# A change to a kernel

A Trainium2 kernel in raw Bass. Each change is traced through the code before it is run; then its result is given, and at the end why.

## The inputs

The reference program's inputs, by name, type and shape:

~~~text
x: float32 [1, 2048, 256]
cond_1024: float32 [1, 256]
ctx_1024: float32 [1, 1601, 256]
mask_BxS2_bf0: bool [1, 1601]
L0_xcond_ln1_w: float32 [512, 256]
L0_xcond_ln1_b: float32 [512]
L0_xcond_ln2_w: float32 [512, 256]
L0_xcond_ln2_b: float32 [512]
L0_xcond_ln3_w: float32 [512, 256]
L0_xcond_ln3_b: float32 [512]
L0_xcond_qkv_w: float32 [768, 256]
L0_xcond_sa_out_w: float32 [256, 256]
L0_xcond_q_w: float32 [256, 256]
L0_xcond_k_w: float32 [256, 256]
L0_xcond_v_w: float32 [256, 256]
L0_xcond_ca_out_w: float32 [256, 256]
L0_xcond_ffn_w1: float32 [1024, 256]
L0_xcond_ffn_b1: float32 [1024]
L0_xcond_ffn_w2: float32 [256, 1024]
L0_xcond_ffn_b2: float32 [256]
L1_xcond_Wq: float32 [256, 256]
L1_xcond_bq: float32 [256]
L1_xcond_Wkv: float32 [256, 512]
L1_xcond_bkv: float32 [512]
L1_xcond_Wp: float32 [256, 256]
L1_xcond_bp: float32 [256]
L1_xcond_Wss_q: float32 [256, 512]
L1_xcond_bss_q: float32 [512]
L1_xcond_Wss_kv: float32 [256, 512]
L1_xcond_bss_kv: float32 [512]
L2_xcond_ln_gamma: float32 [256]
L2_xcond_ln_beta: float32 [256]
L2_xcond_Wq: float32 [256, 256]
L2_xcond_Wk: float32 [256, 256]
L2_xcond_Wv: float32 [256, 256]
L2_xcond_router_W: float32 [768, 3]
L2_xcond_router_b: float32 [3]
L2_xcond_e_w1: float32 [3, 768, 512]
L2_xcond_e_b1: float32 [3, 512]
L2_xcond_e_w2: float32 [3, 512, 256]
L2_xcond_e_b2: float32 [3, 256]
L2_xcond_gate_w1: float32 [768, 256]
L2_xcond_gate_b1: float32 [256]
L2_xcond_gate_w2: float32 [256, 256]
L2_xcond_gate_b2: float32 [256]
L2_xcond_out_w: float32 [256, 256]
L2_xcond_out_b: float32 [256]
L3_xcond_ada_w: float32 [256, 1536]
L3_xcond_ada_b: float32 [1536]
L3_xcond_qkv_w: float32 [256, 768]
L3_xcond_qkv_b: float32 [768]
L3_xcond_sa_proj_w: float32 [256, 256]
L3_xcond_sa_proj_b: float32 [256]
L3_xcond_q_w: float32 [256, 256]
L3_xcond_q_b: float32 [256]
L3_xcond_kv_w: float32 [256, 512]
L3_xcond_kv_b: float32 [512]
L3_xcond_ca_proj_w: float32 [256, 256]
L3_xcond_ca_proj_b: float32 [256]
L3_xcond_fc1_w: float32 [256, 1024]
L3_xcond_fc1_b: float32 [1024]
L3_xcond_fc2_w: float32 [1024, 256]
L3_xcond_fc2_b: float32 [256]
~~~

## The kernel

This version passes the check below. Parts that the changes do not touch are left out, as marked.

~~~python
from contextlib import ExitStack
import concourse.bass as bass
from concourse import mybir
F32 = mybir.dt.float32
BF16 = mybir.dt.bfloat16
F32R = mybir.dt.float32r
U8 = mybir.dt.uint8
ALU = mybir.AluOpType
ACT = mybir.ActivationFunctionType
AX = mybir.AxisListType.X
P = 128
T = 2048
D = 256
NH = 16
DH = D // NH
# ... lines 16 to 18 left out
CH = 512
NCH = T // CH
KD = D // P
FF = 1024
NE = 3
RH = 512
HG = 4
NG = NH // HG
# ... lines 27 to 30 left out
HALF_ROWS = P // HALVES
HP = HG // HALVES
PAIR_ROWS = DH * len(Q_PART)
MASK_ROW = PAIR_ROWS
MAX_ROW = MASK_ROW + 1
KROWS = MAX_ROW + PARTS
QRING = 3
QT = CH // P
NU = NG * NCH
KLOAD = 16 * 2 * HALVES * len(K_PART)
LOAD = 16 * HALVES * len(Q_PART)
TURN_AFTER = 3
# ... lines 43 to 49 left out
        self.sem = sem
        self.start = CREDIT
    def at(self, n):
        return self.start + n
    def advance(self, n):
        self.start += n
# ... lines 56 to 59 left out
def setup_phase(nc, m, d):
# ... lines 61 to 63 left out
    s_st, s_rs, s_n, s_tr, s_ev, s_ones, s_d = (m.sig[n] for n in (
        "stats", "rstd", "normed", "turned", "turn_saved", "ones", "dve"))
    s_mk, s_mkd, s_const, s_out = (m.sig[n] for n in ("mask_in", "mask_step", "const_set", "stored0"))
    with ExitStack() as ctx:
# ... lines 68 to 81 left out
        rows = sb("rows", [P, 3, CH])
# ... lines 83 to 95 left out
        ps = ctx.enter_context(nc.psum_tensor("su_ps", [P, 8, CH], F32))
# ... lines 97 to 138 left out
        def _(act):
# ... lines 140 to 143 left out
            act.dma_start(ct[0:L, NC2 - 1, :], d["ctx"][(NC2 - 1) * P:NS2, :]).then_inc(s_load.sem, 16)
# ... lines 145 to 147 left out
            act.wait_ge(s_st.sem, s_st.at(1))
            nc.scalar.activation(std[:, :], var[:, :], ACT.Sqrt).then_inc(s_rs.sem, 1)
            turn = 0
            for src in range(2):
                if src == 1:
                    act.wait_ge(s_row.sem, s_row.at(1))
                    nc.scalar.copy(rows[:, 0:NROW - 1, :], ps[:, 0:NROW - 1, :]).then_inc(s_rowv.sem, 1)
                    nc.scalar.copy(rows[:, NROW - 1, 0:D], ps[:, NROW - 1, 0:D]).then_inc(s_rowv.sem, 1)
                    nc.scalar.copy(rows[0:96, NROW - 1, D:CH], ps[0:96, NROW - 1, D:CH]).then_inc(s_rowv.sem, 1)
                    act.wait_ge(s_cols.sem, s_cols.at(1))
                for t4 in range(4):
                    for k in range(KD):
# ... lines 160 to 162 left out
                        if src == 0:
                            nc.scalar.copy(dst, ps[:, 4 + turn % 4, 0:n]).then_inc(s_ev.sem, 1)
# ... lines 165 to 171 left out
        def _(dve):
# ... lines 173 to 175 left out
            for i, c in enumerate((cond, silu_cond)):
                for k in range(KD):
                    last = nc.vector.tensor_scalar(cond_bc[:, i, k, :], ones[:, :], cols(c, k), None, ALU.mult)
# ... lines 179 to 190 left out
            nc.vector.tensor_scalar(var[0:L, NC2 - 1:NC2], mv[0:L, NC2 - 1, 1:2], 1e-5, None, ALU.add
                                    ).then_inc(s_st.sem, 1)
# ... lines 193 to 195 left out
            for t in range(NC2):
                r = tile_rows(NS2, t)
                nc.vector.tensor_scalar(cn[0:r, t, :], ct[0:r, t, :], mv[0:r, t, 0:1], rstd[0:r, t:t + 1],
                                        ALU.subtract, ALU.mult).then_inc(s_n.sem, 1)
# ... lines 200 to 202 left out
            nc.vector.tensor_scalar(mask_bias[:, :], as_f[0:1, :], MASK_BIAS, None, ALU.mult).then_inc(s_mkd.sem, 1)
            nc.vector.reduce_sum(left[:, :], as_f[:, :], AX).then_inc(s_mkd.sem, 1)
            dve.wait_ge(s_mkd.sem, s_mkd.at(3))
            nc.vector.tensor_scalar(left[:, :], left[:, :], -1.0, float(NS2), ALU.mult, ALU.add
# ... lines 207 to 210 left out
            nc.vector.tensor_scalar(m.none_left[:, :], inv[:, :], 0.0, None, ALU.mult).then_inc(s_mkd.sem, 1)
# ... lines 212 to 238 left out
        def _(pe):
# ... lines 240 to 274 left out
            for b in range(NROW):
                for q in range(4):
                    r = P if 16 * b + 4 * 3 + q < NJ else 96
                    last = pe.transpose(ps[:, b, q * P:q * P + r], rows[0:r, b, q * P:(q + 1) * P],
# ... lines 279 to 286 left out
    for s, k in ((s_in, 32), (s_load, 32), (m.sig["x_in"], 16), (m.sig["x_stats"], NT), (s_w, 16 * NLOAD),
                 (s_cond, 1), (s_bc, 1), (s_row, 1),
                 (s_rowv, 3), (s_mod, 1), (s_gate, 2), (s_modv, 1), (s_cols, 1), (s_st, 1), (s_rs, 1), (s_n, NC2),
# ... lines 290 to 300 left out
def norm_phase(nc, m, hT, eps, scale, shift, loads):
    s_st, s_rs, s_rec, s_n, s_np, s_tr = (m.sig[n] for n in ("stats", "rstd", "recip", "normed", "normed_pool", "turned"))
    PER = CH // P
    with ExitStack() as ctx:
# ... lines 305 to 310 left out
        ps = ctx.enter_context(nc.psum_tensor(f"nm{m.uid}_ps", [P, NCH * KD, CH], F32))
# ... lines 312 to 317 left out
        def _(dve):
            nc.vector.tensor_scalar(var[:, :], m.x_mean_var[:, :, 1], eps, None, ALU.add).then_inc(s_st.sem, 1)
# ... lines 320 to 322 left out
            for t in range(NT):
                if t % PER < PER - 1:
                    nc.vector.tensor_scalar(xn[:, t, :], m.x[:, t, :], m.x_mean_var[:, t, 0:1], rstd[:, t:t + 1],
                                            ALU.subtract, ALU.mult).then_inc(s_n.sem, 1)
            for c in range(NCH):
# ... lines 328 to 331 left out
                else:
                    nc.vector.tensor_scalar(dst, src, cols(m.mod, scale + 1), cols(m.mod, shift + 1),
                                            ALU.mult, ALU.add)
        @block.gpsimd
        def _(pool):
            pool.wait_ge(s_rec.sem, s_rec.at(1))
            for t in range(PER - 1, NT, PER):
                nc.gpsimd.tensor_scalar(xn[:, t, :], m.x[:, t, :], m.x_mean_var[:, t, 0:1], rstd[:, t:t + 1],
                                        ALU.subtract, ALU.mult).then_inc(s_np.sem, 1)
        @block.scalar
        def _(act):
            act.wait_ge(s_st.sem, s_st.at(1))
            nc.scalar.activation(std[:, :], var[:, :], ACT.Sqrt).then_inc(s_rs.sem, 1)
            for c in range(NCH):
                act.wait_ge(s_tr.sem, s_tr.at(c * KD + 1))
                src, dst = ps[:, c * KD, :], hT[:, 0, c * CH:(c + 1) * CH]
                if scale is None:
                    nc.scalar.copy(dst, src)
# ... lines 350 to 361 left out
    for s, k in ((s_st, 1), (s_rs, 1), (s_rec, 1), (s_n, NCH * (PER - 1)), (s_np, NCH), (s_tr, NCH * KD)):
        s.advance(k)
def load_keys(m, sp, kst, f, nk, signal):
    for c, part in enumerate(K_PART):
        heads = m.k_parts[part, f * P:(f + 1) * P, 0:nk].rearrange("(g i e d) t -> e d g i t", d=DH, e=HALVES, i=HP)
        for e in range(HALVES):
            low = HALF_ROWS * e + DH * c
            for g in range(2):
                sp.dma_start(kst[low:low + DH, 2 * f + g, :, 0:nk].bitcast(F32), heads[e, :, g]).then_inc(signal.sem, 16)
def load_queries(m, sp, qst, u, signal):
    c, g = divmod(u, NG)
    for b, part in enumerate(Q_PART):
        heads = m.q_parts[part, g * HG * DH:(g + 1) * HG * DH, c * CH:(c + 1) * CH].rearrange(
            "(i e d) t -> e d i t", d=DH, e=HALVES)
        for e in range(HALVES):
            low = HALF_ROWS * e + DH * b
            sp.dma_start(qst[low:low + DH, u % QRING, :, :].bitcast(F32), heads[e]).then_inc(signal.sem, 16)
def load_constant_rows(nc, m, sp, kst, qst, nk, masked, signal):
    mask = m.mask_row if masked else m.const_rows
    for e in range(HALVES):
        low = HALF_ROWS * e
        for dst, src in ((kst[low + MASK_ROW:low + MAX_ROW, :, :, 0:nk].rearrange("r g i n -> r (g i) n"), mask[0:1, 0:nk]),
                         (qst[low + MASK_ROW:low + MAX_ROW, :, :, :].rearrange("r u i n -> r (u i) n"),
                          m.const_rows[1:2, 0:CH]),
                         (kst[low + MAX_ROW:low + KROWS, :, :, 0:nk].rearrange("r g i n -> r (g i) n"),
                          m.const_rows[1:KROWS - MASK_ROW, 0:nk])):
            rows, n = src.shape
            sp.dma_start(dst.bitcast(F32), src.unsqueeze(1).broadcast_to([rows, dst.shape[1], n])).then_inc(signal.sem, 16)
def projection_phase(nc, m, nload, feature_jobs, token_jobs, rope, operands=None):
    s_w, s_pr, s_tk, s_rot, s_rv, s_f2, s_p1, s_sp, s_d = (
# ... lines 392 to 396 left out
    with ExitStack() as ctx:
# ... lines 398 to 403 left out
        ps = ctx.enter_context(nc.psum_tensor(f"pj{m.uid}_ps", [P, 4, CH], F32))
        pr = ctx.enter_context(nc.psum_tensor(f"pj{m.uid}_pr", [P, 2, CH], F32))
# ... lines 406 to 410 left out
        def _(sp):
            if stored:
                kst, qst, nk, masked = operands
                load_constant_rows(nc, m, sp, kst, qst, nk, masked, m.sig["constants"])
                NK = -(-nk // CH)
            for f in split:
# ... lines 417 to 419 left out
                if f == NK + 1:
                    for r in range(R):
                        sp.wait_ge(s_slot[r].sem, s_slot[r].at(16 * len(range(r, NK + 1, R))))
                    load_queries(m, sp, qst, 0, m.sig["q_in0"])
                    load_keys(m, sp, kst, 0, nk, m.sig["k_in0"])
# ... lines 425 to 427 left out
        def _(pe):
            pe.wait_ge(s_w.sem, s_w.at(16 * nload))
            def rotate(f):
                n = feature_jobs[f][2]
                pe.wait_ge(s_tk.sem, s_tk.at(f + 1))
# ... lines 433 to 435 left out
            for i in range(NJ):
                pe.wait_ge(s_tk.sem, s_tk.at(i - 3))
# ... lines 438 to 450 left out
        whole = s_f2 if rope else s_tk
        def take_feature(engine, f):
# ... lines 453 to 462 left out
            if rope:
                op = nc.scalar.copy(dst, ps[:, f % 4, 0:n])
# ... lines 465 to 468 left out
            op.then_inc(s_tk.sem, 1)
        @block.vector
        def _(dve):
            dve.wait_ge(s_w.sem, s_w.at(16 * nload))
            def times_cos(f):
                n, c0 = feature_jobs[f][2], feature_jobs[f][6]
                dve.wait_ge(s_tk.sem, s_tk.at(f + 1))
# ... lines 476 to 478 left out
                nc.vector.tensor_tensor(final[:, f % R, 0:n], feat[:, f % R, 0:n], m.cos[:, c0:c0 + n], ALU.mult
                                        ).then_inc(s_d.sem, 1)
            def rotated(f):
                n, c0 = feature_jobs[f][2], feature_jobs[f][6]
                dve.wait_ge(s_rot.sem, s_rot.at(f + 1))
                nc.vector.tensor_tensor(turned[:, f % R, 0:n], pr[:, f % 2, 0:n], m.sin[:, c0:c0 + n], ALU.mult
# ... lines 485 to 499 left out
                    else:
                        take_feature(dve, i)
                if rope and 1 <= i <= NF:
                    rotated(i - 1)
                if stored and i >= lag:
                    leave_rest(i - lag)
            for i in range(NF, NJ):
                _, r, _, bias, dst = token_jobs[i - NF]
                dve.wait_ge(s_pr.sem, s_pr.at(i + 1))
                if bias is None:
                    op = nc.vector.tensor_copy(dst, ps[0:r, i % 4, 0:D])
                else:
                    op = nc.vector.tensor_tensor(dst, ps[0:r, i % 4, 0:D], bias[0:r, :], ALU.add)
                op.then_inc(s_tk.sem, 1)
        @block.scalar
        def _(act):
            def first_part(f):
                n = feature_jobs[f][2]
                act.wait_ge(whole.sem, whole.at(f + 1))
                if f >= R:
                    act.wait_ge(s_slot[f % R].sem, s_slot[f % R].at(16 * (f // R)))
                nc.scalar.copy(parts[:, f % R, 0, 0:n], final[:, f % R, 0:n]).then_inc(s_p1.sem, 1)
            lag = 2 if rope else 0
            for i in range(NF + lag):
                if rope and i < NF:
                    take_feature(act, i)
                if stored and 0 <= i - lag < NF:
                    first_part(i - lag)
    s_w.advance(16 * nload)
    for s in (s_pr, s_tk):
        s.advance(NJ)
    if rope:
        for s in (s_rot, s_rv, s_f2, s_d):
            s.advance(NF)
    if stored:
        for s in (s_p1, s_sp):
            s.advance(NF)
        for r in range(R):
            s_slot[r].advance(16 * len(range(r, NF, R)))
def piece_keys(nk):
    whole = nk // CH
    rest = nk - whole * CH
    rest += rest % 2
    return [(i * CH, CH) for i in range(whole)], (nk - rest, rest)
def max_stream(nk):
    whole, (_, rest) = piece_keys(nk)
    out, starts, turns = [], [], {}
    for u in range(NU):
        starts.append(len(out))
        pieces = []
        for i in range(HP):
            for qt in range(QT):
                pieces += [("part", u, i, qt, k, e) for k in range(len(whole)) for e in range(HALVES)]
                if rest and qt == 1:
                    pieces += [("rest", u, i, 0, len(whole), e) for e in range(HALVES)]
        for n, piece in enumerate(pieces):
            out.append(piece)
            if n == TURN_AFTER - 1 and u:
                turns[u - 1] = len(out)
                out.append(("turn", u - 1))
    turns[NU - 1] = len(out)
    out.append(("turn", NU - 1))
    return out, starts, turns
def attention_phase(nc, m, nk, masked, values, operands):
    v_src, vw, vb = values
    kst, qst = operands
    s_k = [m.sig["k_in0"], m.sig["k_in1"]]
    s_q = [m.sig[f"q_in{i}"] for i in range(QRING)]
    s_st, s_p, s_av, s_acc, s_mx, s_mt, s_nm, s_m1, s_ones, s_mo, s_mi, s_init = (
        m.sig[n] for n in ("scores_ready", "probs_ready", "av_done", "acc_saved", "max_ready", "max_taken",
                           "maxes_ready", "m_part1", "ones_set", "m_out", "m_in", "constants"))
    s_pr, s_tk, s_vb = (m.sig[n] for n in ("proj_ready", "proj_taken", "v_biased"))
    KT = -(-nk // P)
    whole, (rest_key, rest) = piece_keys(nk)
    NP = len(whole) + (rest > 0)
    items = HG * QT
    stream, starts, turns = max_stream(nk)
    LEAD = 16
    FIRST = turns[0] + LEAD - TURN_AFTER
    PER_UNIT = starts[2] - starts[1]
# ... lines 580 to 593 stand in the diff
            def spread_max(U):
                sp.wait_ge(s_mt.sem, s_mt.at(turns[U] + 1))
                sp.dma_start(m.m_scratch[U % 2].rearrange("a i q -> i a q"), mparts[:, U % 2, :, :].bitcast(F32)
                             ).then_inc(s_mo.sem, 16)
                sp.wait_ge(s_mo.sem, s_mo.at(16 * (U + 1)))
                for e in range(HALVES):
                    low = HALF_ROWS * e + MAX_ROW
                    sp.dma_start(qst[low:low + PARTS, U % QRING, :, :].bitcast(F32),
                                 m.m_scratch[U % 2, :, e * HP * QT:(e + 1) * HP * QT, :].rearrange(
                                     "a (h i) q -> a h (i q)", h=HP)).then_inc(s_mi.sem, 16)
            load_keys(m, sp, kst, 1, nk, s_k[1])
            for u in range(1, QRING):
                load_queries(m, sp, qst, u, s_q[u % QRING])
# ... lines 607 to 623 stand in the diff
                    c, g = divmod(u, NG)
                    rows = slice(HALF_ROWS * e, HALF_ROWS * e + MAX_ROW)
                    if n == starts[u]:
                        pe.wait_ge(s_q[u % QRING].sem, s_q[u % QRING].at(LOAD * (u // QRING + 1)))
# ... lines 628 to 653 stand in the diff
                    last = pe.matmul(acc[32 * j:32 * j + 2 * DH, :], vst[0:r, s, g * HG + j, :],
# ... lines 655 to 664 stand in the diff
            t = 0
            for n in range(FIRST):
                take_piece(n)
                if n % 3 == 2 and t < KT:
                    project_v(t)
                    t += 1
            assert t == KT
            pe.wait_ge(s_tk.sem, s_tk.at(KT))
# ... lines 673 to 679 stand in the diff
                if s == 0:
                    pe.wait_ge(s_mi.sem, s_mi.at(32 * (U + 1)))
                for pair in range(HP):
                    other = 1
                    if n < end:
# ... lines 685 to 692 stand in the diff
                if G:
                    weigh(G - 1)
            weigh(NU * KT - 1)
        @block.scalar
        def _(act):
            def save_acc(U):
                c, g = divmod(U, NG)
                act.wait_ge(s_av.sem, s_av.at((U + 1) * KT))
                nc.scalar.copy(m.attn[:, g * T + c * CH:g * T + (c + 1) * CH], acc[:, :]).then_inc(s_acc.sem, 1)
# ... lines 702 to 717 stand in the diff
            save_acc(NU - 1)
        @block.vector
        def _(dve):
            for n in range(len(stream)):
                what, u, *at = stream[n]
                if what == "turn":
# ... lines 724 to 733 stand in the diff
                i, qt, part, e = at
                if n == starts[u]:
# ... lines 736 to 746 stand in the diff
                    nc.vector.reduce_max(mmax[:, u % 2, :, :], mpart[:, u % 2, :, :, :], AX).then_inc(s_nm.sem, 1)
        @block.gpsimd
        def _(pool):
            nc.gpsimd.memset(vst[:, :, :, DH:2 * DH], 1.0).then_inc(s_ones.sem, 1)
            if vb is not None:
                for t in range(KT):
                    r = tile_rows(nk, t)
                    pool.wait_ge(s_tk.sem, s_tk.at(t + 1))
                    nc.gpsimd.tensor_tensor(vst[0:r, t, :, 0:DH], vst[0:r, t, :, 0:DH],
                                            vb[0:r, :].rearrange("p (h e) -> p h e", e=DH), ALU.add
                                            ).then_inc(s_vb.sem, 1)
    for s in s_k:
# ... lines 759 to 766 stand in the diff
    for s in (s_mx, s_mt):
        s.advance(len(stream))
    s_init.advance(NCONST)
    s_ones.advance(1)
    s_mo.advance(16 * NU)
    s_mi.advance(32 * NU)
    s_pr.advance(KT)
    s_tk.advance(KT)
    if vb is not None:
        s_vb.advance(KT)
def output_phase(nc, m, weight, bias, gate, extra=None):
    s_w, s_o, s_rd, s_a, s_at, s_as, s_y, s_x, s_wf, s_xb = (
        m.sig[n] for n in ("weights", "o_turned", "recip", "normalised", "a_turned", "a_saved", "y_ready",
                           "x_added", "w_folded", "x_biased"))
    nload = 1 + (bias is not None)
    with ExitStack() as ctx:
        m.uid += 1
        sb = lambda n, s, t=F32: ctx.enter_context(nc.sbuf_tensor(f"op{m.uid}_" + n, s, t))
        w = sb("w", [P, KD, D])
        bb = sb("bb", [P, D])
        rd = sb("rd", [P, 2, NH])
        a = sb("a", [P, 2, NH, DH])
        aT = sb("aT", [P, 2, KD, P])
        po = ctx.enter_context(nc.psum_tensor(f"op{m.uid}_po", [P, 2, CH], F32))
        pt = ctx.enter_context(nc.psum_tensor(f"op{m.uid}_pt", [P, 2, CH], F32))
        py = ctx.enter_context(nc.psum_tensor(f"op{m.uid}_py", [P, 2, CH], F32))
        block = ctx.enter_context(nc.Block())
        @block.sync
        def _(sp):
            sp.dma_start(w[:, :, :], weight.rearrange("(k p) n -> p k n", p=P)).then_inc(s_w.sem, 16)
            if bias is not None:
                sp.dma_start(bb[:, :], bias.partition_broadcast(P)).then_inc(s_w.sem, 16)
        @block.gpsimd
        def _(pool):
            pool.wait_ge(s_w.sem, s_w.at(16 * nload))
            if gate is not None:
                for k in range(KD):
                    last = nc.gpsimd.tensor_tensor(w[:, k, :], w[:, k, :], m.gates[:, gate, :], ALU.mult)
                last.then_inc(s_wf.sem, 1)
                nc.gpsimd.tensor_tensor(bb[:, :], bb[:, :], m.gates[:, gate, :], ALU.mult).then_inc(s_wf.sem, 1)
                pool.wait_ge(s_wf.sem, s_wf.at(2))
            if extra is not None:
                nc.gpsimd.tensor_scalar(bb[:, :], bb[:, :], extra[:, :], None, ALU.add).then_inc(s_wf.sem, 1)
                pool.wait_ge(s_wf.sem, s_wf.at(1))
            if bias is not None:
                for t in range(NT):
                    nc.gpsimd.tensor_tensor(m.x[:, t, :], m.x[:, t, :], bb[:, :], ALU.add).then_inc(s_xb.sem, 1)
        @block.tensor
        def _(pe):
            def open_heads(t):
                pe.wait_ge(s_a.sem, s_a.at(t - 1))
                for g in range(NG):
                    last = pe.transpose(po[:, t % 2, g * P:(g + 1) * P],
                                        m.attn[:, g * T + t * P:g * T + (t + 1) * P], m.ident[:, :])
                last.then_inc(s_o.sem, 1)
            def turn_back(t):
                pe.wait_ge(s_a.sem, s_a.at(t + 1))
                pe.wait_ge(s_as.sem, s_as.at(t - 1))
                for k in range(KD):
                    last = pe.transpose(pt[:, t % 2, k * P:(k + 1) * P],
                                        a[:, t % 2, k * (NH // KD):(k + 1) * (NH // KD), :].rearrange(
                                            "p h e -> p (h e)"), m.ident[:, :])
                last.then_inc(s_at.sem, 1)
            def project(t):
                pe.wait_ge(s_as.sem, s_as.at(t + 1))
                pe.wait_ge(s_x.sem, s_x.at(t - 1))
                for k in range(KD):
                    last = pe.matmul(py[:, t % 2, 0:D], aT[:, t % 2, k, :], w[:, k, :],
                                     start=(k == 0), stop=(k == KD - 1))
                last.then_inc(s_y.sem, 1)
            for t in range(NT + 2):
                if t < NT:
                    open_heads(t)
                if 1 <= t <= NT:
                    turn_back(t - 1)
                if t == 2:
                    pe.wait_ge(s_w.sem, s_w.at(16 * nload))
                    if gate is not None:
                        pe.wait_ge(s_wf.sem, s_wf.at(2))
                if t >= 2:
                    project(t - 2)
        @block.scalar
        def _(act):
            for t in range(NT):
                act.wait_ge(s_at.sem, s_at.at(t + 1))
                act.wait_ge(s_y.sem, s_y.at(t - 1))
                nc.scalar.copy(aT[:, t % 2, :, :].rearrange("p k n -> p (k n)"), pt[:, t % 2, 0:D]
                               ).then_inc(s_as.sem, 1)
        @block.vector
        def _(dve):
            for t in range(NT + 2):
                if t < NT:
                    heads = po[:, t % 2, :].rearrange("p (h e) -> p h e", e=2 * DH)
                    dve.wait_ge(s_o.sem, s_o.at(t + 1))
                    nc.vector.reciprocal(rd[:, t % 2, :], heads[:, :, DH]).then_inc(s_rd.sem, 1)
                    dve.wait_ge(s_rd.sem, s_rd.at(t + 1))
                    dve.wait_ge(s_at.sem, s_at.at(t - 1))
                    nc.vector.tensor_tensor(a[:, t % 2, :, :], heads[:, :, 0:DH],
                                            rd[:, t % 2, :].unsqueeze(2).broadcast_to([P, NH, DH]), ALU.mult
# ... lines 866 to 886 left out
def ffn_phase(nc, m, hT, norm, w1, b1_col, w2, b2, gate, out):
# ... lines 888 to 898 left out
    with ExitStack() as ctx:
# ... lines 900 to 913 left out
        pu = ctx.enter_context(nc.psum_tensor(f"ff{m.uid}_pu", [P, RU, CH], F32))
        py = ctx.enter_context(nc.psum_tensor(f"ff{m.uid}_py", [P, 2, PER, D], F32))
# ... lines 916 to 927 left out
        def _(pool):
            pool.wait_ge(s_w.sem, s_w.at(48))
            if gate is not None:
                for k in range(NF):
                    last = nc.gpsimd.tensor_tensor(w2s[:, k, :], w2s[:, k, :], m.gates[:, gate, :], ALU.mult)
                last.then_inc(s_wf.sem, 1)
                nc.gpsimd.tensor_tensor(bb[:, :], bb[:, :], m.gates[:, gate, :], ALU.mult).then_inc(s_wf.sem, 1)
# ... lines 935 to 972 left out
        def _(act):
            def cut_w2(b):
                if gate is not None:
                    act.wait_ge(s_wf.sem, s_wf.at(1))
                nc.scalar.copy(w2_block(w2r[0], b), w2_block(w2s, b)).then_inc(s_w2h.sem, 1)
            act.wait_ge(s_w.sem, s_w.at(48))
            for b in range(WB):
                nc.scalar.copy(w1_block(w1r[0], b), w1_block(w1s, b)).then_inc(s_w1h.sem, 1)
            for i in range(NI + 1):
# ... lines 982 to 989 left out
                if i >= 1:
                    act.wait_ge(s_g.sem, s_g.at(i))
                    act.wait_ge(s_ud.sem, s_ud.at(i - RG))
                    nc.scalar.copy(hr[0][:, (i - 1) % RG, :], hid[:, (i - 1) % RG, :]).then_inc(s_hh.sem, 1)
# ... lines 994 to 1048 left out
def evidence_phase(nc, m, qT, kT, evT):
# ... lines 1050 to 1055 left out
    with ExitStack() as ctx:
        m.uid += 1
        sb = lambda n, s, t=F32: ctx.enter_context(nc.sbuf_tensor(f"ev{m.uid}_" + n, s, t))
        probs = sb("probs", [P, 2, NS2])
# ... lines 1060 to 1064 left out
        ps = ctx.enter_context(nc.psum_tensor(f"ev{m.uid}_ps", [P, 4, CH], F32))
        pt = ctx.enter_context(nc.psum_tensor(f"ev{m.uid}_pt", [P, 2, CH], F32))
        po = ctx.enter_context(nc.psum_tensor(f"ev{m.uid}_po", [P, 2, CH], F32))
# ... lines 1068 to 1070 left out
        def _(pe):
            def score(t):
                pe.wait_ge(s_e.sem, s_e.at(t))
                for b in range(4):
                    n = min(CH, NS2 - b * CH)
                    for k in range(KD):
                        last = pe.matmul(ps[:, b, 0:n], qT[:, k, t * P:(t + 1) * P], kT[:, k, b * CH:b * CH + n],
                                         start=(k == 0), stop=(k == KD - 1))
                last.then_inc(s_sc.sem, 1)
            def turn(t):
                pe.wait_ge(s_pn.sem, s_pn.at(t + 1))
                for g, (a, b) in enumerate(GROUPS):
                    i = t * NGR + g
                    pe.wait_ge(s_ts.sem, s_ts.at(i - 1))
                    for kt in range(a, b):
                        r = tile_rows(NS2, kt)
                        last = pe.transpose(pt[0:r, i % 2, (kt - a) * P:(kt - a + 1) * P],
                                            probs[:, t % 2, kt * P:kt * P + r], m.ident[:, :])
# ... lines 1089 to 1100 left out
            for t in range(NT + 5):
                if t < NT:
                    score(t)
# ... lines 1104 to 1108 left out
        def _(dve):
# ... lines 1110 to 1112 left out
            for t in range(NT + 6):
                if t >= 8 and t % 4 < KD:
                    save(t // 4 - 2, t % 4)
                if t < NT:
                    dve.wait_ge(s_sc.sem, s_sc.at(t + 1))
                    nc.vector.reduce_max(cols(mx, t), allkeys, AX).then_inc(s_mx.sem, 1)
                    dve.wait_ge(s_mx.sem, s_mx.at(t + 1))
                    nc.vector.tensor_scalar(cols(nb, t), cols(mx, t), -SC, None, ALU.mult).then_inc(s_nb.sem, 1)
# ... lines 1121 to 1123 left out
                    nc.vector.tensor_scalar(probs[:, t % 2, :], probs[:, t % 2, :], cols(rden, t), None, ALU.mult
                                            ).then_inc(s_pn.sem, 1)
        @block.scalar
        def _(act):
            def save_turned(t):
                for g, (a, b) in enumerate(GROUPS):
# ... lines 1130 to 1134 left out
                    nc.scalar.copy(probsT[0:r, (t // 4) % 2, a:b, (t % 4) * P:(t % 4 + 1) * P],
                                   pt[0:r, i % 2, 0:(b - a) * P].rearrange("p (a b) -> p a b", b=P)
                                   ).then_inc(s_ts.sem, 1)
            for t in range(NT + 1):
                if t < NT:
                    act.wait_ge(s_nb.sem, s_nb.at(t + 1))
                    act.wait_ge(s_tr.sem, s_tr.at(NGR * (t - 1)) if t else s_tr.at(0))
                    nc.scalar.activation(probs[:, t % 2, :], allkeys, ACT.Exp, bias=cols(nb, t), scale=SC,
# ... lines 1143 to 1151 left out
def fold_phase(nc, m, d, w2o, b2o, loads):
    s_w, s_pr, s_tk, s_o, s_bc = (m.sig[n] for n in ("weights", "proj_ready", "proj_taken", "ones", "cond_bc"))
    RT = RH // P
    with ExitStack() as ctx:
# ... lines 1156 to 1163 left out
        ps = ctx.enter_context(nc.psum_tensor(f"fo{m.uid}_ps", [P, 4, CH], F32))
# ... lines 1165 to 1178 left out
        def _(pe):
            pe.wait_ge(s_w.sem, s_w.at(96))
            pe.wait_ge(s_bc.sem, s_bc.at(1))
            for i in range(NE * (RT + 1)):
                e, r = divmod(i, RT + 1)
                pe.wait_ge(s_tk.sem, s_tk.at(i - 3))
# ... lines 1185 to 1189 left out
        def _(dve):
            dve.wait_ge(s_w.sem, s_w.at(96))
            dve.wait_ge(s_o.sem, s_o.at(1))
            for e in range(NE):
                for k in range(KD):
                    last = nc.vector.tensor_scalar(b2bc[:, e, k, :], ones[:, :], b2[:, e, k:k + 1], None, ALU.mult)
            last.then_inc(s_bc.sem, 1)
            for i in range(NE * (RT + 1)):
                e, r = divmod(i, RT + 1)
                dve.wait_ge(s_pr.sem, s_pr.at(i + 1))
                if r < RT:
                    nc.vector.tensor_copy(w2o[:, e, r, :], ps[:, i % 4, 0:D]).then_inc(s_tk.sem, 1)
                else:
                    nc.vector.tensor_tensor(b2o[:, e, :], ps[:, i % 4, 0:D], ob[:, :], ALU.add).then_inc(s_tk.sem, 1)
# ... lines 1204 to 1206 left out
    for s in (s_pr, s_tk):
# ... lines 1208 to 1219 left out
def expert_phase(nc, m, nxT, evT, weights, nload, w2o, b2o):
# ... lines 1221 to 1224 left out
    RT = RH // P
    KC = 2 * KD
    NU = KD + NE * RT
    with ExitStack() as ctx:
# ... lines 1229 to 1231 left out
        hid = sb("hid", [P, 2, NU, CH])
# ... lines 1233 to 1240 left out
        pu = ctx.enter_context(nc.psum_tensor(f"ex{m.uid}_pu", [P, 2, CH], F32))
        pr = ctx.enter_context(nc.psum_tensor(f"ex{m.uid}_pr", [P, CH], F32))
        pg = ctx.enter_context(nc.psum_tensor(f"ex{m.uid}_pg", [P, 2, CH], F32))
        py = ctx.enter_context(nc.psum_tensor(f"ex{m.uid}_py", [P, NE, CH], F32))
# ... lines 1245 to 1248 left out
        def _(pe):
            def up(c):
                for f in range(NU):
                    i = c * NU + f
# ... lines 1253 to 1268 left out
            def open_gate(c):
                pe.wait_ge(s_g.sem, s_g.at(c * NU + KD))
# ... lines 1271 to 1277 left out
            def down(c):
                pe.wait_ge(s_g.sem, s_g.at((c + 1) * NU))
# ... lines 1280 to 1296 left out
        def _(act):
            def silus(c):
                for f in range(NU):
                    i = c * NU + f
# ... lines 1301 to 1307 left out
            for c in range(NCH):
                act.wait_ge(s_rs.sem, s_rs.at(c + 1))
                nc.scalar.activation(rexp[:, :, :], logit[:, :, :], ACT.Exp).then_inc(s_re.sem, 1)
# ... lines 1311 to 1315 left out
        def _(dve):
            dve.wait_ge(s_w.sem, s_w.at(16 * nload))
            for c in range(NCH):
# ... lines 1319 to 1323 left out
                nc.vector.reduce_max(rmax[:, :], logit[:, :, :], AX).then_inc(s_rm.sem, 1)
# ... lines 1325 to 1337 left out
                nc.vector.tensor_tensor(prob[:, :, :], rexp[:, :, :],
                                        rmax[:, :].unsqueeze(2).broadcast_to([P, 4, NE]), ALU.mult
# ... lines 1340 to 1342 left out
                for q in range(4):
                    t = 4 * c + q
                    for e in range(NE):
# ... lines 1346 to 1351 left out
                        if e == 0:
                            op = nc.vector.tensor_scalar(summed[:, :], biased[:, e, :], p, None, ALU.mult)
                        else:
                            dve.wait_ge(s_ya.sem, s_ya.at(i))
                            op = nc.vector.scalar_tensor_tensor(out=summed[:, :], in0=biased[:, e, :], scalar=p,
                                                                in1=summed[:, :], op0=ALU.mult, op1=ALU.add)
                        op.then_inc(s_ya.sem, 1)
                    dve.wait_ge(s_ya.sem, s_ya.at((t + 1) * NE))
                    nc.vector.tensor_tensor(summed[:, :], summed[:, :], gate[:, q, :], ALU.mult).then_inc(s_gy.sem, 1)
# ... lines 1361 to 1365 left out
    for s in (s_u, s_g):
        s.advance(NCH * NU)
# ... lines 1368 to 1375 left out
proj_taken rot_ready rot_taken feat_final part1 rest part2 parts_ready stored0 stored1 stored2 stored3
# ... lines 1377 to 1381 left out
def build(nc, d, out):
    m = Machine()
    m.uid = 0
    m.L = NS2 - (NC2 - 1) * P
    m.col, at = {}, 0
# ... lines 1387 to 1392 left out
    with ExitStack() as ctx:
        sb = lambda n, s, t=F32: ctx.enter_context(nc.sbuf_tensor(n, s, t))
        m.sig = {n: Signal(ctx.enter_context(nc.semaphore(n))) for n in SIGNALS}
        m.x = sb("x_sb", [P, NT, D])
        m.attn = sb("attn", [P, NG * T])
# ... lines 1398 to 1409 left out
        m.m_scratch = dram("m_scratch", (2, PARTS, HG * QT, P), F32)
# ... lines 1411 to 1421 left out
        def feature(w, wcol, src, n_src, bias, parts, keep=None):
            jobs = []
            for c0 in range(0, n_src, CH):
                n = min(CH, n_src - c0)
                for f in range(KD):
# ... lines 1427 to 1430 left out
                    jobs.append((lhs, rhs, n, None if bias is None else bias + f, store, kept, c0))
            return jobs
        def token(w, wcol, src, n_src, bias_bc):
            jobs = []
            for t in range(-(-n_src // P)):
                r = tile_rows(n_src, t)
                jobs.append(([src[:, k, t * P:t * P + r] for k in range(KD)], r,
# ... lines 1438 to 1441 left out
        def attend(masked, norm, q, k, v, rope, k_src, nk):
            with ExitStack() as cx:
                m.uid += 1
                tile = lambda n, s, t=F32: cx.enter_context(nc.sbuf_tensor(f"{n}{m.uid}", s, t))
                operands = (tile("kst", [P, NG, HP, nk + nk % 2], F32R),
                            tile("qst", [P, QRING, HP, CH], F32R))
                vw = tile("v_weights", [P, KD, D])
                vb = tile("v_bias", [P, D]) if v[2] is not None else None
                loads = [(vw[:, :, :], view(v[0])[:, :, v[1]:v[1] + D])]
                if vb is not None:
                    loads.append((vb[:, :], v[2].partition_broadcast(P)))
                qkv(norm, q, k, None, rope, k_src, nk, operands + (nk, masked), loads)
                attention_phase(nc, m, nk, masked, (k_src, vw, vb), operands)
        def qkv(norm, q, k, v, rope, k_src, nk, operands, more_loads=(), keep=None):
            with ExitStack() as cx:
# ... lines 1457 to 1459 left out
                for w, _, _ in (q, k) if store else (q, k, v):
                    if w not in tiles:
                        n = d[w].shape[1]
                        tiles[w] = cx.enter_context(nc.sbuf_tensor(f"w{m.uid}_{len(tiles)}", [P, KD, n], F32))
                        loads.append((tiles[w][:, :, :], view(w)))
                if rope:
# ... lines 1466 to 1468 left out
                    for a, b in ((m.swap, "swap"), (m.cos, "cos"), (m.sin, "sin")):
                        loads.append((a[:, :], d[b]))
                bias = None
                if not store and v[2] is not None:
                    bias = cx.enter_context(nc.sbuf_tensor(f"vb{m.uid}", [P, D], F32))
                    loads.append((bias[:, :], v[2].partition_broadcast(P)))
# ... lines 1475 to 1514 left out
def kernel(**inputs):
# ... lines 1516 to 1518 left out
    a = {n: np.ascontiguousarray(v) for n, v in inputs.items()}
# ... lines 1520 to 1538 left out
    half = DH // 2
    freq = (np.float32(1.0) / np.power(np.float32(10000.0), np.arange(half, dtype=np.float32) / np.float32(half))
            ).astype(np.float32)
    angle = np.arange(T, dtype=np.float32)[None, :] * freq[:, None]
    arrays["cos"] = np.tile(np.cos(angle), (P // half, 1)).astype(np.float32)
    arrays["sin"] = np.tile(np.concatenate([-np.sin(angle), np.sin(angle)]), (P // DH, 1)).astype(np.float32)
    swap = np.zeros((P, P), np.float32)
    swap[np.arange(P), np.arange(P) ^ half] = 1.0
# ... lines 1547 to 1555 left out
    arrays = {"in_" + n: np.ascontiguousarray(v) for n, v in arrays.items()}
    nc = bacc.Bacc("TRN2", target_bir_lowering=False, num_devices=1)
    d = {n[3:]: nc.dram_tensor(n, v.shape, mybir.dt.from_np(v.dtype), kind="ExternalInput").ap()
         for n, v in arrays.items()}
# ... lines 1560 to 1563 left out
~~~

## The check

Each version is built for the chip and then run in the instruction-level simulator with its race detector on. The run must end, and the outputs must be finite and agree with the reference within bounds. A version can fail by a data race, a semaphore race, a deadlock, NaN or inf, wrong values, a read of memory that it has not written, or a refusal by the build. The simulator fills memory that was never written with NaN and refuses most reads of bytes that still belong to an earlier tile.

## Change 1, to the kernel above

~~~diff
--- before.py
+++ after.py
@@ -580,14 +580,15 @@
     with ExitStack() as ctx:
         m.uid += 1
         sb = lambda n, s, t=F32: ctx.enter_context(nc.sbuf_tensor(f"at{m.uid}_" + n, s, t))
+        order = []
         vst = sb("vst", [P, NT, NH, 2 * DH])
         probs = sb("probs", [P, 2, HG, CH])
         mpart = sb("mpart", [P, 2, HALVES, HP * QT, NP])
         mmax = sb("mmax", [P, 2, HALVES, HP * QT])
         mparts = sb("mparts", [items, 2, PARTS, P], F32R)
-        scores = ctx.enter_context(nc.psum_tensor(f"at{m.uid}_scores", [P, 4, CH], F32))
+        scores = ctx.enter_context(nc.psum_tensor(f"at{m.uid}_scores", [P, 3, CH], F32))
         acc = ctx.enter_context(nc.psum_tensor(f"at{m.uid}_acc", [P, CH], F32))
-        mxp = ctx.enter_context(nc.psum_tensor(f"at{m.uid}_mxp", [P, 3, CH], F32))
+        mxp = ctx.enter_context(nc.psum_tensor(f"at{m.uid}_mxp", [P, 4, CH], F32))
         block = ctx.enter_context(nc.Block())
         @block.sync
         def _(sp):
@@ -607,17 +608,17 @@
             for U in range(NU):
                 spread_max(U)
                 if 1 <= U and U + 2 < NU:
-                    sp.wait_ge(s_st.sem, s_st.at(U * 2 * KT))
+                    sp.wait_ge(s_st.sem, s_st.at(U * HG * KT))
                     load_queries(m, sp, qst, U + 2, s_q[(U + 2) % QRING])
             sp.wait_ge(s_mi.sem, s_mi.at(32 * NU))
         @block.tensor
         def _(pe):
             def take_piece(n):
                 what, u, *at = stream[n]
-                pe.wait_ge(s_mt.sem, s_mt.at(n - 2))
+                pe.wait_ge(s_mt.sem, s_mt.at(n - 3))
                 if what == "turn":
                     pe.wait_ge(s_nm.sem, s_nm.at(u + 1))
-                    last = pe.transpose(mxp[0:items, n % 3, 0:P], mmax[:, u % 2, :, :].rearrange("p e n -> p (e n)"),
+                    last = pe.transpose(mxp[0:items, n % 4, 0:P], mmax[:, u % 2, :, :].rearrange("p e n -> p (e n)"),
                                         m.ident[:, :])
                 else:
                     i, qt, part, e = at
@@ -628,26 +629,26 @@
                         pe.wait_ge(s_k[g // 2].sem, s_k[g // 2].at(KLOAD))
                     if what == "part":
                         key, width = whole[part]
-                        last = pe.matmul(mxp[:, n % 3, 0:width], qst[rows, u % QRING, i, qt * P:(qt + 1) * P],
+                        last = pe.matmul(mxp[:, n % 4, 0:width], qst[rows, u % QRING, i, qt * P:(qt + 1) * P],
                                          kst[rows, g, i, key:key + width], start=True, stop=True)
                     else:
                         for t in range(QT):
-                            last = pe.matmul(mxp[:, n % 3, t * rest:(t + 1) * rest],
+                            last = pe.matmul(mxp[:, n % 4, t * rest:(t + 1) * rest],
                                              qst[rows, u % QRING, i, t * P:(t + 1) * P],
                                              kst[rows, g, i, rest_key:nk], start=True, stop=True)
                 last.then_inc(s_mx.sem, 1)
-            def score(U, s, j):
+            def score(U, s, j, h):
                 G = U * KT + s
                 r = tile_rows(nk, s)
                 rows = slice(HALF_ROWS * (j % HALVES), HALF_ROWS * (j % HALVES) + KROWS)
-                pe.wait_ge(s_p.sem, s_p.at(2 * (G - 1) + j // 2 + 1))
-                return pe.matmul(scores[0:r, j, :], kst[rows, U % NG, j // 2, s * P:s * P + r],
+                pe.wait_ge(s_p.sem, s_p.at(h - 2))
+                return pe.matmul(scores[0:r, h % 3, :], kst[rows, U % NG, j // 2, s * P:s * P + r],
                                  qst[rows, U % QRING, j // 2, :], start=True, stop=True)
             def weigh(G):
                 U, s = divmod(G, KT)
                 g = U % NG
                 r = tile_rows(nk, s)
-                pe.wait_ge(s_p.sem, s_p.at(2 * G + 2))
+                pe.wait_ge(s_p.sem, s_p.at(HG * (G + 1)))
                 if s == 0:
                     pe.wait_ge(s_acc.sem, s_acc.at(U))
                 for j in range(HG):
@@ -655,10 +656,10 @@
                                      probs[0:r, G % 2, j, :], start=(s == 0), stop=(s == KT - 1))
                 last.then_inc(s_av.sem, 1)
             def project_v(t):
-                pe.wait_ge(s_tk.sem, s_tk.at(t - 3))
+                pe.wait_ge(s_tk.sem, s_tk.at(t - 2))
                 r = tile_rows(nk, t)
                 for k in range(KD):
-                    last = pe.matmul(scores[0:r, t % 4, 0:D], v_src[:, k, t * P:t * P + r], vw[:, k, :],
+                    last = pe.matmul(scores[0:r, t % 3, 0:D], v_src[:, k, t * P:t * P + r], vw[:, k, :],
                                      start=(k == 0), stop=(k == KD - 1))
                 last.then_inc(s_pr.sem, 1)
             pe.wait_ge(s_init.sem, s_init.at(NCONST))
@@ -673,7 +674,7 @@
             if vb is not None:
                 pe.wait_ge(s_vb.sem, s_vb.at(KT))
             pe.wait_ge(s_ones.sem, s_ones.at(1))
-            n = FIRST
+            n, h = FIRST, 0
             for G in range(NU * KT):
                 U, s = divmod(G, KT)
                 end = min(FIRST + (G + 1) * PER_UNIT // KT, len(stream))
@@ -685,8 +686,10 @@
                         take_piece(n)
                         other = 1 - stream[n][-1] if stream[n][0] != "turn" else 1
                         n += 1
-                    score(U, s, 2 * pair + other)
-                    score(U, s, 2 * pair + 1 - other).then_inc(s_st.sem, 1)
+                    for j in (2 * pair + other, 2 * pair + 1 - other):
+                        score(U, s, j, h).then_inc(s_st.sem, 1)
+                        order.append(j)
+                        h += 1
                 while n < end:
                     take_piece(n)
                     n += 1
@@ -702,16 +705,15 @@
             for t in range(KT):
                 r = tile_rows(nk, t)
                 act.wait_ge(s_pr.sem, s_pr.at(t + 1))
-                nc.scalar.copy(vst[0:r, t, :, 0:DH], scores[0:r, t % 4, 0:D].rearrange("p (h e) -> p h e", e=DH)
+                nc.scalar.copy(vst[0:r, t, :, 0:DH], scores[0:r, t % 3, 0:D].rearrange("p (h e) -> p h e", e=DH)
                                ).then_inc(s_tk.sem, 1)
             for G in range(NU * KT):
                 U, s = divmod(G, KT)
                 r = tile_rows(nk, s)
                 act.wait_ge(s_av.sem, s_av.at(G - 1))
-                for half in range(2):
-                    act.wait_ge(s_st.sem, s_st.at(2 * G + half + 1))
-                    nc.scalar.activation(probs[0:r, G % 2, 2 * half:2 * half + 2, :],
-                                         scores[0:r, 2 * half:2 * half + 2, :], ACT.Exp,
+                for h in range(HG * G, HG * G + HG):
+                    act.wait_ge(s_st.sem, s_st.at(h + 1))
+                    nc.scalar.activation(probs[0:r, G % 2, order[h], :], scores[0:r, h % 3, :], ACT.Exp,
                                          scale=1.0 / DH ** 0.5).then_inc(s_p.sem, 1)
                 if s == 0 and U:
                     save_acc(U - 1)
@@ -724,10 +726,10 @@
                     dve.wait_ge(s_mx.sem, s_mx.at(n + 1))
                     if u > 1:
                         dve.wait_ge(s_mo.sem, s_mo.at(16 * (u - 1)))
-                    nc.vector.tensor_scalar(mparts[:, u % 2, 0, :], mxp[0:items, n % 3, 0:P], -1.0, None, ALU.mult
+                    nc.vector.tensor_scalar(mparts[:, u % 2, 0, :], mxp[0:items, n % 4, 0:P], -1.0, None, ALU.mult
                                             ).then_inc(s_m1.sem, 1)
                     dve.wait_ge(s_m1.sem, s_m1.at(u + 1))
-                    nc.vector.scalar_tensor_tensor(out=mparts[:, u % 2, 1, :], in0=mxp[0:items, n % 3, 0:P], scalar=-1.0,
+                    nc.vector.scalar_tensor_tensor(out=mparts[:, u % 2, 1, :], in0=mxp[0:items, n % 4, 0:P], scalar=-1.0,
                                                    in1=mparts[:, u % 2, 0, :].bitcast(F32), op0=ALU.mult,
                                                    op1=ALU.subtract).then_inc(s_mt.sem, 1)
                     continue
@@ -736,11 +738,11 @@
                     dve.wait_ge(s_nm.sem, s_nm.at(u - 1))
                 dve.wait_ge(s_mx.sem, s_mx.at(n + 1))
                 if what == "part":
-                    nc.vector.reduce_max(mpart[:, u % 2, e, i * QT + qt, part:part + 1], mxp[:, n % 3, 0:whole[part][1]],
+                    nc.vector.reduce_max(mpart[:, u % 2, e, i * QT + qt, part:part + 1], mxp[:, n % 4, 0:whole[part][1]],
                                          AX).then_inc(s_mt.sem, 1)
                 else:
                     nc.vector.reduce_max(mpart[:, u % 2, e, i * QT:(i + 1) * QT, part],
-                                         mxp[:, n % 3, 0:QT * rest].rearrange("p (t n) -> p t n", n=rest),
+                                         mxp[:, n % 4, 0:QT * rest].rearrange("p (t n) -> p t n", n=rest),
                                          AX).then_inc(s_mt.sem, 1)
                 if n + 1 == (starts + [turns[NU - 1]])[u + 1]:
                     dve.wait_ge(s_mt.sem, s_mt.at(n + 1))
@@ -759,8 +761,8 @@
         s.advance(KLOAD)
     for r in range(QRING):
         s_q[r].advance(LOAD * len(range(r, NU, QRING)))
-    s_st.advance(NU * 2 * KT)
-    s_p.advance(NU * 2 * KT)
+    s_st.advance(NU * HG * KT)
+    s_p.advance(NU * HG * KT)
     s_av.advance(NU * KT)
     for s in (s_acc, s_nm, s_m1):
         s.advance(NU)
~~~

### Trace

**Step 1. Hunks in order.**
1. A Python list `order` is added. `scores` goes from 4 PSUM banks to 3, and `mxp` from 3 to 4.
2. The query reload wait on `s_st` changes from `U * 2 * KT` to `U * HG * KT`. `take_piece` waits `s_mt.at(n - 3)`, and the transpose target becomes `n % 4`.
3. Piece matmuls go to `mxp[:, n % 4]`. `score` takes `h`, waits `s_p.at(h - 2)` and writes `scores[.., h % 3]`. `weigh` waits `HG * (G + 1)`.
4. `project_v` uses three slots and `s_tk.at(t - 2)`.
5. `h` starts at 0.
6. Each score increments `s_st`, appends to `order` and advances `h`.
7. ACT copies V from `t % 3`, then runs four exps per G instead of two.
8. DVE's turn reads use `n % 4`.
9. DVE's part and rest reads use `n % 4`.
10. `s_st` and `s_p` advance by `NU * HG * KT`.

**Step 2. PSUM space.** Before: 4 + 1 + 3 = 8 banks. After: 3 + 1 + 4 = 8 banks. Each slot is `CH` = 512 fp32, which is 2 KiB, one bank. The Trainium skill's PSUM page gives 8 banks per partition, so the set fits exactly and each slot is its own bank. SBUF tiles do not change.

**Step 3. The mxp ring.** Does piece n wait for the reader of piece n-4? DVE adds one to `s_mt` per stream item: `reduce_max` for part and rest, and the second instruction (`scalar_tensor_tensor`) for a turn. Items 0..n-4 taken means a count of n-3, and the wait is `s_mt.at(n - 3)`.
- n=0..3: the target is at or below the start credit, so it passes. Banks 0, 1, 2, 3 are fresh.
- n=4: waits for 1, so item 0 has left bank 0.
- n=67: waits for 64, so item 63 (63 % 4 = 3) has left bank 3, and 67 % 4 = 3.

The first half of a turn reads the same bank before the second half, and the second waits `s_m1`, so both reads precede the `s_mt` increment. All DVE reads name `n % 4`: turn (twice), part and rest. PE writes name it at transpose, part and rest. No `% 3` remains on `mxp`.

**Step 4. Negative targets.** `s_mt.at(-3)` and `s_p.at(-2)` need a start of at least 3 and 2. The definition is `self.start = CREDIT`, with its value left out. The passing code already uses `s_tk.at(i - 3)` with i=0 in the projection phase, so offset -3 has been legal for that class of signal, and every `Signal` takes the same credit.

**Step 5. The V projection ring.** Tile t writes bank t % 3 after `s_tk.at(t - 2)`, which means copies 0..t-3 are done. For t=3 the wait is 1, so copy 0 has read bank 0. For t=KT-1 the wait is KT-3, so copy KT-4 is done. ACT reads `scores[0:r, t % 3, 0:D]` after `s_pr.at(t + 1)`. Before the scoring loop PE waits `s_tk.at(KT)`, so every V bank has been drained before score h=0.

**Step 6. The score ring.** Score h overwrites bank h % 3, last read by exp h-3. Exp k increments `s_p` once, so exps 0..h-3 give a count of h-2, the value waited for.
- h=0,1,2: no real wait, banks 0,1,2, already drained by step 5.
- h=3: waits 1, so exp 0 is finished with bank 0.
- G=5: h=20..23 go to banks 2,0,1,2. h=23 waits 21, so exp 20 is finished with bank 2.
- Last: h = 4·NU·KT-1 waits for the exp three before it.

ACT waits `s_st.at(h + 1)`. The skill's TensorE page says matmuls complete in program order, so that count names score h. When PE writes bank h % 3, ACT can be only in the other two, so no bank collision follows.

**Step 7. Row tiles.** Two consecutive scores have opposite `j % HALVES`, so they may run together from different row tiles. Do they share a bank? They go to h % 3 and (h+1) % 3, never equal. Two scores on one bank have an exp between them. Pieces go to `mxp` and weighs to `acc`. The several matmuls of a rest piece share one bank but use the same e, hence one row tile.

**Step 8. `order`.** Which j does exp h store? PE appends j right after emitting score h, so `order[h]` is that score's j. For a pair with `other`=1 it appends 2·pair+1, then 2·pair; with `other`=0 it appends the reverse. Two pairs give a permutation of 0..3 per G, so `probs[.., 0..3, :]` is fully written over rows 0:r. The list must be filled before the scalar body is traced. The tensor body stands before the scalar body; both immediate calling and calling in written order satisfy this. The printed code does not show how Block calls them, which leaves a small doubt. The list is fresh per phase, and `h` also restarts at 0.

**Step 9. probs reuse.** Exp at G writes slot G % 2, last read by `weigh(G-2)`. ACT waits `s_av.at(G - 1)`, which counts weighs 0..G-2. `weigh(G)` waits `s_p` at 4G+4, all four exps of G. For G=0 that is 4. Closed in both directions.

**Step 10. Deadlock.** PE in iteration G needs exp 4G done before score 4G+3. That exp needs `weigh(G-2)`, issued at the end of iteration G-1, hence earlier. At s == 0, `save_acc(U-1)` comes after the four exps of G = U·KT, and waits for `weigh(U·KT-1)`, which PE issues after the scores of that G. Those scores need only exps up to 4G, ahead of `save_acc` on ACT. Next, `weigh(U·KT)` waits `s_acc.at(U)`, supplied by that save. DVE depends on PE pieces and on `s_mo`, never on ACT. No cycle appears.

**Step 11. Query reload.** At U=1 SP waits `s_st` at 4·KT, exactly the scores of unit 0, then fills slot 3 % 3 = 0. At middle U=7 the wait is 28·KT, so units 0..6 are scored, and slot 9 % 3 = 0 last held unit 6. Last, U = NU-3 loads unit NU-1. Pieces of unit U-1 precede its scores on PE. The max rows of unit U+2 are written later by the same SP stream.

**Step 12. Phase totals and operands.** `s_st` and `s_p` each receive NU·KT·4 increments, and both advance by `NU * HG * KT`, so the next attention phase starts right. With KT at 16 that is 1024 per phase, close to `s_mt`'s stream length of over 1000, so the magnitude is not new. The exp reads [r, 512] from one PSUM bank and writes SBUF fp32, which ScalarE may do. The reduce and copy shapes do not change.

**Step 13. Weighing.** No fault was found. The riskiest new access is score h writing `scores[0:r, h % 3, :]` over the bank of exp h-3; `pe.wait_ge(s_p.sem, s_p.at(h - 2))` closes it. The remaining doubt is the build-time dependence of the scalar body on `order`. The forecast is that the version passes.

Verdict before the run: it passes the check (chance of passing: 91 in 100).

### Result

The version passed the check. It also gave the right result on a Trainium2 chip.

## Why change 1 passed

A near version failed with a data race:

~~~text
PsumBankConflict: PSUM bank conflict (core 0): PE WRITE(at5_scores) and the earlier Activation READ(at5_scores) both use PSUM bank 0, partitions 0-31, and nothing orders them: the earlier instruction is Activation instruction #64 and engine PE is only synchronized with Activation instructions through #63.
Prior Instruction I-6807 : ACT TensorCopy wait:S[proj_ready]>=25 out=[dt.float32@at5_vst_set:[[8192, 128], [32, 16], [1, 16]]] in=[dt.float32@at5_scores_set:[[1536, 128], [1, 256]]]  update:S[proj_taken]++1
[cut]
~~~

From that version to this one:

~~~diff
--- before.py
+++ after.py
@@ -657,5 +657,5 @@
                 last.then_inc(s_av.sem, 1)
             def project_v(t):
-                pe.wait_ge(s_tk.sem, s_tk.at(t - 3))
+                pe.wait_ge(s_tk.sem, s_tk.at(t - 2))
                 r = tile_rows(nk, t)
                 for k in range(KD):
~~~

The easiest place to break was the V projection, which now rotates through three PSUM banks instead of four. `project_v` writes `scores[0:r, t % 3, 0:D]`, and ScalarE copies tile t from the same slot and then increments `s_tk`. The last reader of tile t's bank is the copy of tile t-3. Copies 0 to t-3 make a count of t-2, and `pe.wait_ge(s_tk.sem, s_tk.at(t - 2))` waits for exactly that.

The near version kept `s_tk.at(t - 3)`, which proves only copies 0 to t-4. Its message shows the missing one: PE writes `at5_scores` while a `TensorCopy` reads it in bank 0. PE is ordered through Activation #63 but not #64. The read's partition step of 1536 is 3 × 512, the three-slot tensor. In the earlier kernel `t % 4` made `t - 3` the right count.

The attention scores obey the same arithmetic. Score h waits `s_p.at(h - 2)`, so exp h-3 has left bank `h % 3`. Each exp reads one bank after `s_st.at(h + 1)`.

The deciding count comes from the code. That engines must be kept apart per bank and quadrant comes from the Trainium skill's PSUM page and from the message.

The trace in hindsight. The forecast was right. Step 5 decided the place the near version broke, and step 6 did the same for the scores; both recount correctly. Step 7 is false in "Two consecutive scores have opposite `j % HALVES`". That holds within a pair only: 1, 0 followed by `other` = 0 gives 2, so j = 0 and 2 share a half. The separate banks `h % 3` close the risk anyway. Step 10 says DVE depends "never on ACT"; indirectly it does, through `s_mo`, SP's `s_st` wait and PE's `s_p` wait. Turn u needs spread u-2, behind SP's wait for units 0 to u-4 to be scored, so no cycle forms. The pass settles step 8's doubt about tracing order and step 4's left-out `CREDIT`. Both had rested on unprinted lines.

To carry over. When a PSUM ring shared by several users loses a bank, recount every user's reuse wait: with R slots and one increment per read, the write of item n needs a count of n - R + 1. Check the short-lived user, here the V projection, as well as the main loop.
